# A change to a kernel

A Trainium2 kernel in raw Bass. Each change is traced through the code before it is run; then its result is given, and at the end why.

## The inputs

From the reference program:

~~~python
kernel_name = 'mk_xattn_ffn_d2_seqx_r8_5f6793'
~~~

The reference program's inputs, by name, type and shape:

~~~text
x: float32 [2, 256, 512]
ctx_4096: float32 [2, 512, 512]
mask_BxSxS2_ff0: float32 [2, 256, 512]
L0_xattn_x1_scale: float32 [1]
L0_xattn_x1_zp: float32 [1]
L0_xattn_x2_scale: float32 [1]
L0_xattn_x2_zp: float32 [1]
L0_ffn_w_gate: float32 [1376, 512]
L0_ffn_w_up: float32 [1376, 512]
L0_ffn_w_down: float32 [512, 1376]
L1_xattn_wq: float32 [512, 4096]
L1_xattn_wk: float32 [512, 1024]
L1_xattn_wv: float32 [512, 1024]
L1_xattn_wo: float32 [4096, 512]
L1_ffn_gate_w: float32 [1376, 512]
L1_ffn_up_w: float32 [1376, 512]
L1_ffn_down_w: float32 [512, 1376]
L1_ffn_gate_scale: float32 []
L1_ffn_up_scale: float32 []
L1_ffn_down_scale: float32 []
~~~

## The kernel

This version passes the check below. Parts that the changes do not touch are left out, as marked.

~~~python
from contextlib import ExitStack
import numpy as np
import concourse.bass as bass
from concourse import mybir
ALU = mybir.AluOpType
ACT = mybir.ActivationFunctionType
AX = mybir.AxisListType
F32 = mybir.dt.float32
F32R = mybir.dt.float32r
BF16 = mybir.dt.bfloat16
FP8 = mybir.dt.float8e4
U32 = mybir.dt.uint32
U16 = mybir.dt.uint16
I32 = mybir.dt.int32
P = 128
BATCH, SEQ, D, CTX = 2, 256, 512, 512
TOK = BATCH * SEQ
NT = TOK // P
KD = D // P
CTOK = BATCH * CTX
NCT = CTOK // P
NH, NKV, DH = 32, 8, 128
INTER = 1376
NI = -(-INTER // P)
IPAD = NI * P
BLK = 32
NMX = 3 * NI
MXT = 4
NFULL = NMX // MXT
NCH = NFULL + 1
CH = MXT * D
# ... lines 32 to 51 stand in the diff
FLOOR = 1.5 * 2.0 ** 20
HALF = 2 * D
NSLOT = 4
NRAW = 3
# ... lines 56 to 58 left out
NTILE = 4
# ... lines 60 to 62 left out
        self.sem, self.n = sem, 0
# ... lines 64 to 66 left out
def after(eng, sem, value):
    if isinstance(value, int) and value <= 0:
        return
    eng.wait_ge(sem, value)
# ... lines 71 to 74 left out
def build(nc, x, ctx_rows, ctx_cols, mask, scalars, ident, rope_k, rope_q, mxw, mxw_last,
          wk, wv, wq, wo, gate_w, up_w, down_w, k_scr, v_scr, out):
    with ExitStack() as ctx:
        def sem(name):
            return ctx.enter_context(nc.semaphore(name))
        def sb(name, shape, dt, scope=ctx):
            return scope.enter_context(nc.sbuf_tensor(name, shape, dt))
        ps = ctx.enter_context(nc.psum_tensor("ps", [P, 8 * 512], F32))
        psb = ps[:].bitcast(BF16)
        def bank(n, cols=512):
            return ps[:, n * 512:n * 512 + cols]
# ... lines 86 to 91 left out
        X = sb("X", [P, NT, D], F32)
        ropeK = sb("ropeK", [P, 2, CTX], F32)
# ... lines 94 to 100 left out
        meanvar = sb("meanvar", [P, NT, 2], F32)
        var_eps = sb("var_eps", [P, NT], F32)
# ... lines 103 to 120 stand in the diff
            rs1 = sb("rs1", [P, 2, NT], F32, a)
            col = sb("col", [P, D], F32, a)
            f6_amax = sb("f6_amax", [P, 64], F32, a)
            f6_e = sb("f6_e", [P, 64], F32, a)
            f6_r = sb("f6_r", [P, 64], F32, a)
            with ExitStack() as b:
# ... lines 127 to 133 stand in the diff
                silu0 = sb("silu0", [P, 2, 512], F32, b)
                int0 = sb("int0", [P, IPAD], F32, b)
                f6 = sb("f6", [P, NT * D], FP8, b)
# ... lines 137 to 152 stand in the diff
            wo_raw = sb("wo_raw", [P, 2, D], F32, a)
# ... lines 154 to 168 stand in the diff
            int1s = sb("int1s", [P, 2, 2, 512], F32R, a)
# ... lines 170 to 181 stand in the diff
        ln_step = sem("ln_step")
        ln_ready = sem("ln_ready")
        quant_step = sem("quant_step")
        q1_ready, q2_ready = sem("q1_ready"), sem("q2_ready")
        q2_scaled, q2_rounded, q2_clipped = sem("q2_scaled"), sem("q2_rounded"), sem("q2_clipped")
        q1_scaled, q1_rounded, q1_clipped = sem("q1_scaled"), sem("q1_rounded"), sem("q1_clipped")
# ... lines 188 to 194 stand in the diff
        k_sums, k_cosed, k_swapped = sem("k_sums"), sem("k_cosed"), sem("k_swapped")
        k_sined, k_roped, k_copied = sem("k_sined"), sem("k_roped"), sem("k_copied")
        key_cosed, key_sined, key_roped = sem("key_cosed"), sem("key_sined"), sem("key_roped")
        k_stored = [sem(f"k_stored{i}") for i in range(NSLOT)]
        k0_stored = sem("k0_stored")
        v_sums, v_copied = sem("v_sums"), sem("v_copied")
        v_stored = [sem(f"v_stored{i}") for i in range(NSLOT)]
# ... lines 202 to 224 left out
        g1_sums, u1_sums, silu1_ready, int1_ready = sem("g1_sums"), sem("u1_sums"), sem("silu1_ready"), sem("int1_ready")
        int1h_ready, int1_split = sem("int1h_ready"), sem("int1_split")
# ... lines 227 to 233 stand in the diff
                rotation += [("l", 0, 0), ("l", 0, 1), ("l", 0, 2)]
            if i == L0_AT:
                rotation += [("l", 1, 0), ("l", 1, 1), ("l", 1, 2)]
# ... lines 237 to 247 stand in the diff
                return keys_out(i, j)
            if kind == "v":
                return v_copied, VALUES.index((i, j)) + 1
            if kind == "q":
# ... lines 252 to 255 left out
        def _(sp):
            def mx_load(i):
                after(sp, mx_free, 2 * (i - NRAW + 1))
                if i == NFULL:
                    sp.dma_start(mx_raw[:, i % NRAW, 0:D], mxw_last).then_inc(mx_in[i % NRAW], 16)
# ... lines 261 to 268 stand in the diff
                sp.dma_start(k_scr[i, b], k_st[:, slot]).then_inc(k_stored[slot], 16)
            def value_store(i, n):
                seq = VALUES.index((i, n))
                sp.wait_ge(v_copied, seq + 1)
                sp.dma_start(v_scr[4 * n:4 * n + 4, :, i].rearrange("g p c -> p g c"),
                             v_st[:, seq % NSLOT].rearrange("p (g c) -> p g c", g=4)).then_inc(v_stored[seq % NSLOT], 16)
            def stores(units):
                for kind, i, j in units:
                    if kind == "k":
# ... lines 278 to 319 stand in the diff
                sp.wait_ge(k_stored[slot], 16 * ((9 - slot + NSLOT - 1) // NSLOT))
                sp.wait_ge(v_stored[slot], 16 * 2 * NCT // NSLOT)
# ... lines 322 to 341 left out
            def unit(U, u, g):
# ... lines 343 to 355 left out
            sp.dma_start(mask_sb[:], mask.rearrange("(t p) c -> p t c", p=P)).then_inc(mask_in, 16)
# ... lines 357 to 363 stand in the diff
                key_store(i, b)
            sp.wait_ge(ffn0_done, NT)
            for U in range(4):
                unit(U, U, 0)
                if U == 0:
                    key_store(*LATE_KEYS[4])
            for slot in range(NSLOT):
                sp.wait_ge(k_stored[slot], 16 * ((2 * NKV - 2 - slot + NSLOT - 1) // NSLOT))
            with sp.Fori(1, NKV - 1) as g:
                for u in range(4):
                    unit(4 * g + u, u, g)
# ... lines 375 to 393 left out
        def _(pe):
            mm = nc.tensor.matmul
# ... lines 396 to 400 left out
            def turn_quantised(turn):
                for h in range(2):
                    n = take(("q", turn, h))
                    for k in range(2):
                        for t in range(NT):
                            last = nc.tensor.transpose(bank16(n, HALF)[:, k * TOK + t * P:k * TOK + (t + 1) * P],
                                                       q1[:, t, (2 * h + k) * P:(2 * h + k + 1) * P], idb[:])
                    last.then_inc(q1_turned, 1)
            def attention0(b):
                pe.wait_ge(q2_ready, b + 1)
                n = take(("l", b, 0))
                for k in range(KD):
                    last = mm(bank(n), ones[:], q2[:, 4 * b + k], start=(k == 0), stop=(k == KD - 1))
                last.then_inc(l0_sums, 1)
                for t in range(2):
                    n = take(("l", b, t + 1))
                    for k in range(KD):
                        last = mm(bank(n), q1T[:, k, (2 * b + t) * P:(2 * b + t + 1) * P], q2[:, 4 * b + k], start=(k == 0), stop=(k == KD - 1))
                    last.then_inc(l0_sums, 1)
            def mx_turn(i, h):
                pe.wait_ge(mx_ready, i + 1)
                n = mx_bank(i, h)
                after(pe, mx_kept, 2 * i + h - (0 if i < NFULL - 1 else 1))
                for t in range(1 if i == NFULL else 2):
                    for k in range(KD):
                        lo = t * D + k * P
# ... lines 427 to 447 stand in the diff
            def project_context(units):
# ... lines 449 to 463 stand in the diff
                if 0 < i < NFULL - 1:
# ... lines 465 to 480 left out
            def gate_up_slice(t, c):
# ... lines 482 to 485 left out
                for m in range(2):
                    for k in range(KD):
                        last = mm(bank(4 + 2 * (n % 2) + m, w).rearrange("p (t c) -> p t c", c=P), q1T[:, k, t * P:(t + 1) * P],
                                  WT[:, m * NI + lo:m * NI + hi, k * P:(k + 1) * P], start=(k == 0), stop=(k == KD - 1))
                last.then_inc(gu_sums, 1)
# ... lines 491 to 493 left out
            def turn_inter(t):
                pe.wait_ge(intq_ready, t + 1)
                after(pe, intT_ready, t)
                for c in range(NI):
                    last = nc.tensor.transpose(bank16(0, IPAD)[:, c * P:(c + 1) * P], int_q[:, t % 2, c * P:(c + 1) * P], idb[:])
                last.then_inc(intq_turned, 1)
# ... lines 500 to 506 stand in the diff
                        pe.wait_ge(ffn0_done, 3)
# ... lines 508 to 511 left out
                key_part(i, b, LATE_BANK[n], parts)
            def down(t):
                pe.wait_ge(intT_ready, t + 1)
                if t == 1:
                    pe.wait_ge(*keys_out(*LATE_KEYS[0]))
                after(pe, ffn0_done, t - 1)
                for c in range(NI):
                    last = mm(bank(2 + t % 2), int_T[:, t % 2, c * P:(c + 1) * P], WT[:, 2 * NI + c], start=(c == 0), stop=(c == NI - 1))
# ... lines 520 to 546 left out
            def turn_rows():
                for t in range(NT):
                    if t == NT - 1:
                        late_keys(3, range(KD))
                    pe.wait_ge(ln_ready, 2 * NT + t + 1)
                    for k in range(KD):
# ... lines 553 to 562 stand in the diff
                    return
# ... lines 564 to 569 left out
                if isinstance(U, int) and n == 1:
                    pe.wait_ge(*keys_out(*LATE_KEYS[3]))
                cols = slice(b * SEQ + (j % 2) * P, b * SEQ + (j % 2) * P + P)
                three(bank(j % 2), [qt[:, pair, hh, s, cols] for s in range(2)], [kt[:, s, b] for s in range(2)],
                      True, True).then_inc(scores, 1)
            def turn_probs(U, u, j):
# ... lines 576 to 583 left out
                for k in range(4):
                    last = nc.tensor.transpose(bank(2 + i % 2)[:, k * P:(k + 1) * P], prob[:, i, k * P:(k + 1) * P], idf[:])
                last.then_inc(p_turned, 1)
            def weigh(U, u, j, g):
# ... lines 588 to 596 left out
                last = three(bank(4 + v % 2), [vt[:, s, b, k] for s in range(2)], [pT[:, v % 2, s, k] for s in range(2)],
# ... lines 598 to 600 left out
            def query(U, u, j):
# ... lines 602 to 604 left out
                if j == 1:
                    pe.wait_ge(wq_split, H + 1)
                    first = isinstance(H, int) and H <= 2
# ... lines 608 to 663 left out
            def gate_up1_batch(c, b):
                pe.wait_ge(fw_split, 2 * c + 1)
                cols = slice(b * SEQ, (b + 1) * SEQ)
                for m, done in ((0, g1_sums), (1, u1_sums)):
                    for k in range(KD):
                        if c == 0 and m == 0:
                            pe.wait_ge(xtl_ready, KD + 2 * b + k // 2 + 1)
                        last = three(bank(2 * m + c)[:, cols], [fw[c][:, m, s, k * P:(k + 1) * P] for s in range(2)],
# ... lines 672 to 674 left out
            def gate_up1(c, p):
                pe.wait_ge(fw_split, 2 * c + 1)
                after(pe, int1_ready, c - 1)
                for m, done in ((0, g1_sums), (1, u1_sums)):
                    for k in range(KD):
                        last = three(bank(2 * m + p), [fw[p][:, m, s, k * P:(k + 1) * P] for s in range(2)],
                                     [xt_again[:, s, k] for s in range(2)], k == 0, k == KD - 1)
                    last.then_inc(done, 1)
            def down1(c, p):
                pe.wait_ge(fw_split, 2 * c + 2)
                pe.wait_ge(int1_split, c + 1)
                for t in range(NT):
                    last = three(bank(4 + t), [int1s[:, p, s, t * P:(t + 1) * P] for s in range(2)],
# ... lines 688 to 703 left out
        def _(act):
            copy = nc.scalar.copy
            def keep_quantised(turn):
                for h in range(2):
                    act.wait_ge(q1_turned, 2 * turn + h + 1)
                    copy(q1T[:, 2 * h:2 * h + 2].rearrange("p k c -> p (k c)"), bank16(rotating(("q", turn, h)), HALF)).then_inc(q1T_ready, 1)
# ... lines 710 to 726 stand in the diff
                copy(k_own[:, b], bank(n)).then_inc(k_copied, 1)
            def copy_values(i, h):
                seq = VALUES.index((i, h))
                act.wait_ge(v_sums, seq + 1)
                slot = seq % NSLOT
                after(act, v_stored[slot], 16 * (seq // NSLOT))
                copy(v_st[:, slot], bank(rotating(("v", i, h)))).then_inc(v_copied, 1)
            def mx_keep(i, h):
                n = 1 if i == NFULL else 2
                act.wait_ge(mx_turned, 2 * i + h + 1)
                copy(WT[:, MXT * i + 2 * h:MXT * i + 2 * h + n].rearrange("p t c -> p (t c)"), bank16(mx_bank(i, h), n * D)).then_inc(mx_kept, 1)
            def mx_lift(i, h):
                n = D if i == NFULL else HALF
                act.wait_ge(mx_scaled, i + 1)
                after(act, mx_free, 2 * (i - 1) + h + 1)
                lo = LIFT_BANK[h] * 512
                nc.scalar.activation(ps[:, lo:lo + n], mx_raw[:, i % NRAW, h * HALF:h * HALF + n], ACT.Abs, scale=LIFT).then_inc(mx_lifted, 1)
            def rows_scale():
                rows = xhat[:].rearrange("p t d -> p (t d)")
                act.wait_ge(ln_ready, NT)
                act.wait_ge(scal_step, 8)
                nc.scalar.activation(rows, rows, ACT.Identity, bias=sc[:, 1:2], scale=sx[:, 0:1]).then_inc(q1_scaled, 1)
                act.wait_ge(q1_scaled, 1)
                nc.scalar.activation(rows, rows, ACT.Identity, bias=sx[:, 6:7]).then_inc(q1_rounded, 1)
# ... lines 751 to 754 left out
            def context_scale(b):
# ... lines 756 to 758 left out
                act.wait_ge(q2_scaled, b + 1)
# ... lines 760 to 791 stand in the diff
                    context_scale(0)
                for unit in STEPS[i][0][2 if i == 1 else 1:]:
                    copy_unit(unit)
                if i == NFULL - 1:
                    break
                mx_lift(i + 1, 1)
# ... lines 798 to 800 left out
                copy_unit(STEPS[i][1][0])
                mx_keep(i - 1, 1)
# ... lines 803 to 808 stand in the diff
                n, w = 3 * t + c, widths[c]
                act.wait_ge(gu_sums, n + 1)
                after(act, inter_ready, n - 1)
                nc.scalar.activation(silu0[:, n % 2, 0:w], bank(4 + 2 * (n % 2), w), ACT.Silu).then_inc(silu_ready, 1)
# ... lines 813 to 815 left out
            def keep_inter(t):
# ... lines 817 to 822 stand in the diff
            silu_slice0(1, 0)
# ... lines 824 to 830 left out
            copy_keys(*LATE_KEYS[0])
# ... lines 832 to 866 left out
            def unit(U, u, g):
                for j in range(4):
                    if j == 0 and within(U + 2, NH):
                        H = U + 2
# ... lines 871 to 876 left out
                    if j == 3 and within(U - 2, NUNIT):
                        V = U - 2
# ... lines 879 to 915 left out
            for b in range(BATCH):
                for n in range(2):
                    act.wait_ge(xh_turned, KD + 2 * b + n + 1)
                    copy(xt_again[:, 0, 2 * n:2 * n + 2, b * SEQ:(b + 1) * SEQ],
                         bank(HALF_BANK[b] + n).rearrange("p (k c) -> p k c", k=2)).then_inc(xth_ready, 1)
            silu_slice(0, 0)
            inter_high(0, 0)
            with act.Fori(1, (NI + 1) // 2) as it:
                silu_slice(2 * it - 1, 1)
                inter_high(2 * it - 1, 1)
                silu_slice(2 * it, 0)
# ... lines 927 to 939 stand in the diff
            def scale_out(i):
                pool.wait_ge(mx_rounded, i + 1)
                after(pool, mx_turned, 2 * (i - 1))
                n, p, e = width(i), i % 2, i % NRAW
                tt(blocks(mx_w[:, p, 0:n]), blocks(mx_q[:, p, 0:n]), over(mx_e[:, e, 0:n // BLK], n // BLK), ALU.mult).then_inc(mx_ready, 1)
            def fp6_out(dst, n, turn, done):
                pool.wait_ge(f6_clipped, turn + 1)
                tt(blocks(dst), blocks(f6c[:, 0:n]), over(f6_e[:, 0:n // BLK], n // BLK), ALU.mult).then_inc(done, 1)
            def key_rotate(b):
                if b == 0:
                    pool.wait_ge(rk_in, 16)
                pool.wait_ge(k_swapped, b + 1)
                pool.wait_ge(*keys_out(0, b))
                tt(k_swp[:, b], k_swp[:, b], ropeK[:, 1], ALU.mult).then_inc(k_sined, 1)
                tt(k_own[:, b], k_own[:, b], ropeK[:, 0], ALU.mult).then_inc(k_cosed, 1)
# ... lines 955 to 971 stand in the diff
                nc.gpsimd.tensor_scalar(high, raw, 1.0, 1.0, ALU.mult, ALU.mult).then_inc(h_done, 1)
                pool.wait_ge(h_done, count)
                tt(low, raw, high.bitcast(F32), ALU.subtract).then_inc(l_done, 1)
# ... lines 975 to 980 left out
            def unit(U, u, g):
# ... lines 982 to 1063 left out
        def _(dve):
# ... lines 1065 to 1080 left out
            def standardise(lo, hi):
                dve.wait_ge(ln_step, ln.n)
                var, r, step = var_eps[:, lo:hi], rstd[:, lo:hi], newton[:, lo:hi]
# ... lines 1084 to 1119 left out
            def attention0(b):
                dve.wait_ge(l0_sums, 3 * b + 1)
                ts(col[:], bank(rotating(("l", b, 0))), sx[:, 5:6], sx[:, 2:3], ALU.add, ALU.mult).then_inc(l0_read, 1)
                dve.wait_ge(l0_read, 3 * b + 1)
                for t in range(2):
                    dve.wait_ge(l0_sums, 3 * b + t + 2)
                    stt(xhat[:, 2 * b + t], bank(rotating(("l", b, t + 1))), rs1[:, 1, 2 * b + t:2 * b + t + 1], col[:], ALU.add, ALU.add).then_inc(l0_read, 1)
                dve.wait_ge(l0_read, 3 * b + 3)
                for t in range(2 * b, 2 * b + 2):
                    stt(X[:, t], xhat[:, t], sx[:, 4:5], X[:, t], ALU.mult, ALU.add).then_inc(l0_done, 1)
            def width(i):
                return D if i == NFULL else CH
# ... lines 1132 to 1145 stand in the diff
                lo = LIFT_BANK[h] * 1024
                lifted = psb[:, lo:lo + 2 * n].rearrange("p (n h) -> p n h", h=2)[:, :, 1]
                dve.wait_ge(mx_lifted, 2 * i + h + 1)
                stt(v, lifted, FLOOR, v, ALU.max, ALU.add).then_inc(mx_added, 1)
                dve.wait_ge(mx_added, 2 * i + h + 1)
                after(dve, mx_ready, i - 1)
                stt(mx_q[:, p, h * HALF:h * HALF + n], lifted, FLOOR, v, ALU.max, ALU.subtract).then_inc(mx_free, 1)
            def mx_clip(i):
                p, n = i % 2, width(i)
                dve.wait_ge(mx_free, 2 * i + (1 if i == NFULL else 2))
                ts(mx_q[:, p, 0:n], mx_q[:, p, 0:n], 1.5, -1.5, ALU.min, ALU.max).then_inc(mx_rounded, 1)
            def fp6(src, n):
                m = n // BLK
                chain(f6s, nc.vector.tensor_reduce(f6_amax[:, 0:m], blocks(src), AX.X, ALU.max, apply_absolute_value=True))
                chain(f6s, ts(f6_amax[:, 0:m], f6_amax[:, 0:m], 2.0 ** -100, None, ALU.max))
                chain(f6s, ts(f6_amax[:, 0:m].bitcast(U32), f6_amax[:, 0:m].bitcast(U32), EXP_MASK, None, ALU.bitwise_and))
                chain(f6s, ts(f6_r[:, 0:m].bitcast(I32), f6_amax[:, 0:m].bitcast(I32), -1.0, float(0x7F000000), ALU.mult, ALU.add))
                chain(f6s, ts(f6_r[:, 0:m], f6_r[:, 0:m], 2.0 ** -4, None, ALU.mult))
                chain(f6s, tt(blocks(f6[:, 0:n]), blocks(src), over(f6_r[:, 0:m], m), ALU.mult, saturate=False))
            def fp6_clip(n, earlier):
                m = n // BLK
                for s, count in earlier:
                    after(dve, s, count)
                ts(f6_e[:, 0:m], f6_amax[:, 0:m], 2.0 ** 4, None, ALU.mult)
# ... lines 1170 to 1178 stand in the diff
                if i in (L0_AT, L0_AT + 1):
# ... lines 1180 to 1194 left out
                    fp6(rows(xhat[:]), NT * D)
                    fp6_clip(NT * D, [])
# ... lines 1197 to 1204 stand in the diff
                for c, (lo, hi) in enumerate(bounds):
                    n = 3 * t + c
                    dve.wait_ge(silu_ready, n + 1)
                    tt(int0[:, lo:hi], silu0[:, n % 2, 0:hi - lo], bank(5 + 2 * (n % 2), hi - lo), ALU.mult).then_inc(inter_ready, 1)
# ... lines 1209 to 1236 left out
            def rows_low_again(b):
                cols = slice(b * SEQ, (b + 1) * SEQ)
# ... lines 1239 to 1247 left out
            def unit(U, u, g):
                for j in range(4):
# ... lines 1250 to 1268 left out
                    if j == 0 and within(U + 2, NH):
                        H = U + 2
# ... lines 1271 to 1399 left out
~~~

## The check

Each version is built for the chip and then run in the instruction-level simulator with its race detector on. The run must end, and the outputs must be finite and agree with the reference within bounds. A version can fail by a data race, a semaphore race, a deadlock, NaN or inf, wrong values, a read of memory that it has not written, or a refusal by the build. The simulator fills memory that was never written with NaN and refuses most reads of bytes that still belong to an earlier tile.

## Change 1, to the kernel above

~~~diff
--- before.py
+++ after.py
@@ -32,20 +32,21 @@
 ROW_BANKS = [4, 5, 0, 7]
 HALF_BANK = (0, 4)
 STEPS = (
-    ([("v", 0, 0), ("v", 1, 0), ("v", 2, 0), ("v", 3, 0)], [("k", 0, 1)]),
-    ([("v", 0, 1), ("v", 1, 1), ("k", 1, 0)], [("k", 1, 1)]),
-    ([("v", 2, 1), ("k", 2, 0)], [("v", 3, 1)]),
-    ([("k", 2, 1), ("v", 4, 0)], [("v", 4, 1)]),
-    ([("k", 3, 0), ("k", 3, 1)], [("v", 5, 0)]),
-    ([("v", 5, 1), ("k", 4, 0)], [("k", 4, 1)]),
-    ([("v", 6, 0), ("v", 6, 1)], [("v", 7, 0)]),
-    ([("v", 7, 1), ("k", 5, 0)], []),
+    ([("v", 0, 0), ("v", 1, 0), ("v", 2, 0), ("v", 3, 0)], [("v", 4, 0)]),
+    ([("v", 5, 0), ("v", 6, 0), ("v", 7, 0)], [("v", 0, 1)]),
+    ([("v", 1, 1), ("v", 2, 1)], [("v", 3, 1)]),
+    ([("v", 4, 1), ("v", 5, 1)], [("v", 6, 1)]),
+    ([("v", 7, 1), ("k", 0, 0)], [("k", 1, 0)]),
+    ([("k", 0, 1), ("k", 1, 1)], [("k", 2, 0)]),
+    ([("k", 2, 1), ("k", 3, 0)], [("k", 3, 1)]),
+    ([("k", 4, 0), ("k", 4, 1), ("k", 5, 0)], []),
 )
 LATE_KEYS = ((5, 1), (6, 0), (6, 1), (7, 0), (7, 1))
 LATE_BANK = (3, 6, 2, 1, 3)
 VALUES = [unit[1:] for step in STEPS for part in step for unit in part if unit[0] == "v"]
-KEYS_AT = {1: 2, 2: 3, 4: 4, 5: 5}
+KEYS = [unit[1:] for step in STEPS for part in step for unit in part if unit[0] == "k"] + list(LATE_KEYS)
 Q_AT, L0_AT = 1, 4
+V_LAST = 4
 EXP_MASK = 0x7F800000
 ROUND = 1.5 * 2.0 ** 23
 LIFT = 2.0 ** 22
@@ -103,18 +104,18 @@
         rstd = sb("rstd", [P, NT], F32)
         newton = sb("newton", [P, NT], F32)
         with ExitStack() as a:
-            ctxT = sb("ctxT", [P, KD, CTOK], F32, a)
-            wk_sb = sb("wk_sb", [P, 2, KD, DH], F32, a)
+            ctx_lo = sb("ctx_lo", [P, KD, CTOK], F32R, a)
+            ctxT = ctx_lo[:].bitcast(F32)
+            wk_lo01 = sb("wk_lo01", [P, 2, KD, DH], F32R, a)
             k_st = sb("k_st", [P, NSLOT, CTX], F32, a)
             wv_sb = sb("wv_sb", [P, KD, NKV * DH], F32, a)
             v_st = sb("v_st", [P, NSLOT, 512], F32, a)
             mx_raw = sb("mx_raw", [P, NRAW, CH], F32, a)
             mx_w = sb("mx_w", [P, 2, CH], BF16, a)
             mx_q = sb("mx_q", [P, 2, CH], BF16, a)
-            mx_amax = sb("mx_amax", [P, CH // BLK], F32, a)
+            mx_amax = sb("mx_amax", [P, NRAW, CH // BLK], F32, a)
             mx_e = sb("mx_e", [P, NRAW, CH // BLK], F32, a)
             mx_r = sb("mx_r", [P, NRAW, CH // BLK], F32, a)
-            sb("pad", [P, 64], F32, a)
             WT = sb("WT", [P, NMX, D], BF16, a)
             q1 = sb("q1", [P, NT, D], BF16, a)
             q1T = sb("q1T", [P, KD, TOK], BF16, a)
@@ -127,7 +128,6 @@
                 ctx_f = sb("ctx_f", [P, NCT, D], F32, b)
                 q2 = sb("q2", [P, NCT, D], BF16, b)
             with ExitStack() as b:
-                sb("skip_ctx_f", [P, NCT, D], F32, b)
                 k_swp = sb("k_swp", [P, 2, CTX], F32, b)
                 k_own = sb("k_own", [P, 2, CTX], F32, b)
             with ExitStack() as b:
@@ -137,16 +137,22 @@
                 f6c = sb("f6c", [P, NT * D], BF16, b)
                 int_q = sb("int_q", [P, 2, IPAD], BF16, b)
                 int_T = sb("int_T", [P, 2, IPAD], BF16, b)
+                wk_hi01 = sb("wk_hi01", [P, 2, KD, DH], F32R, b)
+        with ExitStack() as a:
+            sb("skip_ctx_wk_k", [P, KD * CTOK + 2 * KD * DH + NSLOT * CTX], F32, a)
+            ctx_hi = sb("ctx_hi", [P, KD, CTOK], F32R, a)
+            wk_lo23 = sb("wk_lo23", [P, 2, KD, DH], F32R, a)
+            wk_hi23 = sb("wk_hi23", [P, 2, KD, DH], F32R, a)
         with ExitStack() as a:
             wo_sb = sb("wo_sb", [P, 2, 2, 2, D], F32R, a)
             ffn_raw = sb("ffn_raw", [P, 2, 3, D], F32, a)
-            mask_sb = sb("mask_sb", [P, NT, CTX], F32, a)
-            xt = sb("xt", [P, 2, KD, TOK], F32R, a)
+            pT = sb("pT", [P, 2, 2, 4, 512], F32R, a)
+            vt = sb("vt", [P, 2, 2, 4, DH], F32R, a)
             kr = sb("kr", [P, 2, CTX], F32, a)
             kr_swp = sb("kr_swp", [P, 2, CTX], F32, a)
             vr = sb("vr", [P, 2, 4, DH], F32, a)
+            mask_sb = sb("mask_sb", [P, NT, CTX], F32, a)
             kt = sb("kt", [P, 2, 2, CTX], F32R, a)
-            vt = sb("vt", [P, 2, 2, 4, DH], F32R, a)
             wq_raw = sb("wq_raw", [P, 2, KD, DH], F32, a)
             wq_sb = sb("wq_sb", [P, 2, 2, KD, DH], F32R, a)
             ropeQ = sb("ropeQ", [P, 2, SEQ], F32, a)
@@ -154,15 +160,14 @@
             oT = sb("oT", [P, 2, 2, 512], F32R, a)
             q_cos = sb("q_cos", [P, TOK], F32, a)
             q_swp = sb("q_swp", [P, TOK], F32, a)
-            pT = sb("pT", [P, 2, 2, 4, 512], F32R, a)
+            xt = sb("xt", [P, 2, KD, TOK], F32R, a)
             prob = sb("prob", [P, NTILE, CTX], F32, a)
             qt = sb("qt", [P, 2, 2, 2, TOK], F32R, a)
             nmax = sb("nmax", [P, NTILE], F32, a)
             rsum = sb("rsum", [P, NTILE], F32, a)
             rinv = sb("rinv", [P, NTILE], F32, a)
         with ExitStack() as a:
-            sb("skip_raw_mask", [P, 8 * D + 6 * D + NT * CTX], F32, a)
-            xt_again = sb("xt_again", [P, 2, KD, TOK], F32R, a)
+            sb("skip_wo_raw_p_v", [P, 8 * D + 6 * D + 16 * 512 + 4 * 4 * DH], F32, a)
             fw_odd = sb("fw_odd", [P, 3, 2, D], F32R, a)
             silu1 = sb("silu1", [P, 2, 512], F32, a)
             int1 = sb("int1", [P, 2, 512], F32, a)
@@ -170,12 +175,17 @@
             fw_even = sb("fw_even", [P, 3, 2, D], F32R, a)
             fw = (fw_even, fw_odd)
             res = sb("res", [P, NT, D], F32, a)
+            sb("skip_o_q", [P, 5 * 512], F32, a)
+            xt_again = sb("xt_again", [P, 2, KD, TOK], F32R, a)
         x_in, id_in, sc_in = sem("x_in"), sem("id_in"), sem("sc_in")
         ctx_in = [sem(f"ctx_in{i}") for i in range(2)]
-        ctxT_in = [sem(f"ctxT_in{i}") for i in range(2)]
-        wv_in = [sem(f"wv_in{i}") for i in range(2)]
+        ctxT0_in = [sem(f"ctxT0_in{k}") for k in range(KD)]
+        wv0_in = [sem(f"wv0_in{k}") for k in range(KD)]
+        ctxT1_in, wv1_in = sem("ctxT1_in"), sem("wv1_in")
+        ctx_high, ctx_split = sem("ctx_high"), sem("ctx_split")
+        wk_high, wk_split = sem("wk_high"), sem("wk_split")
         rk_in = sem("rk_in")
-        wk_in = [sem(f"wk_in{i}") for i in range(2)]
+        wk_in = [sem(f"wk_in{i}") for i in range(4)]
         mx_in = [sem(f"mx_in{i}") for i in range(NRAW)]
         consts_ready = sem("consts_ready")
         scal_step = sem("scal_step")
@@ -188,7 +198,8 @@
         q1_turned, q1T_ready = sem("q1_turned"), sem("q1T_ready")
         l0_sums, l0_read = sem("l0_sums"), sem("l0_read")
         l0_done = sem("l0_done")
-        mxa_step, mx_lifted, mx_added = sem("mxa_step"), sem("mx_lifted"), sem("mx_added")
+        mx_peak, mx_expo = sem("mx_peak"), sem("mx_expo")
+        mx_lifted, mx_added = sem("mx_lifted"), sem("mx_added")
         mx_scale, mx_scaled, mx_rounded = sem("mx_scale"), sem("mx_scaled"), sem("mx_rounded")
         mx_free = sem("mx_free")
         mx_ready, mx_turned, mx_kept = sem("mx_ready"), sem("mx_turned"), sem("mx_kept")
@@ -227,7 +238,7 @@
         d1_sums, res_ready, stored = sem("d1_sums"), sem("res_ready"), sem("stored")
         rotation = []
         for i in range(NFULL):
-            rotation += STEPS[i][0] + STEPS[i][1]
+            rotation += STEPS[i][0][1 if i == 0 else 0:] + STEPS[i][1]
             if i == Q_AT:
                 rotation += [("q", 0, 0), ("q", 0, 1)]
             if i == L0_AT - 1:
@@ -237,11 +248,18 @@
         rotation += [("q", 1, 0), ("q", 1, 1)]
         place = {unit: n for n, unit in enumerate(rotation)}
         def rotating(unit):
+            if unit == ("v", 0, 0):
+                return 0
             return ROTATE[place[unit] % len(ROTATE)]
         def mx_bank(i, h):
             return 2 if i in (NFULL - 2, NFULL - 1) and h == 1 else 0
         def keys_out(i, b):
-            return k_copied, 2 * i + b + 1
+            return k_copied, KEYS.index((i, b)) + 1
+        def keys_summed(i, b):
+            return k_sums, KEYS.index((i, b)) + 1
+        def wk_parts(i):
+            low, high = (wk_lo01, wk_hi01) if i % 4 < 2 else (wk_lo23, wk_hi23)
+            return high[:, i % 2], low[:, i % 2]
         def drained(unit):
             kind, i, j = unit
             if kind == "k":
@@ -261,8 +279,9 @@
                 else:
                     sp.dma_start(mx_raw[:, i % NRAW], mxw[i]).then_inc(mx_in[i % NRAW], 16)
             def k_load(i):
-                after(sp, k_sums, 2 * (i - 1))
-                sp.dma_start(wk_sb[:, i % 2], wk[i]).then_inc(wk_in[i % 2], 16)
+                if i >= 4:
+                    sp.wait_ge(*keys_summed(i - 4, 1))
+                sp.dma_start(wk_parts(i)[1].bitcast(F32), wk[i]).then_inc(wk_in[i % 4], 16)
             def key_store(i, b):
                 slot = (2 * i + b - 2) % NSLOT
                 sp.wait_ge(*keys_out(i, b))
@@ -278,42 +297,50 @@
                         key_store(i, j)
                     else:
                         value_store(i, j)
-            def ctxT_load(b):
-                sp.dma_start(ctxT[:, :, b * CTX:(b + 1) * CTX], ctx_cols[:, b * CTX:(b + 1) * CTX].rearrange("(k p) c -> p k c", p=P)).then_inc(ctxT_in[b], 16)
-            def wv_load(n):
-                sp.dma_start(wv_sb[:, :, n * 512:(n + 1) * 512],
-                             wv[:, n * 512:(n + 1) * 512].rearrange("(k p) c -> p k c", p=P)).then_inc(wv_in[n], 16)
+            def slice_load(k):
+                sp.dma_start(ctxT[:, k, 0:CTX], ctx_cols[k * P:(k + 1) * P, 0:CTX]).then_inc(ctxT0_in[k], 16)
+                sp.dma_start(wv_sb[:, k, 0:512], wv[k * P:(k + 1) * P, 0:512]).then_inc(wv0_in[k], 16)
             def ctx_load(b):
                 rows = slice(b * CTX, (b + 1) * CTX)
                 sp.dma_start(ctx_f[:, 4 * b:4 * b + 4], ctx_rows[rows, :].rearrange("(t p) d -> p t d", p=P)).then_inc(ctx_in[b], 16)
-            k_load(0)
-            ctxT_load(0)
             sp.dma_start(X[:], x.rearrange("(t p) d -> p t d", p=P)).then_inc(x_in, 16)
+            slice_load(0)
             sp.dma_start(sc[:], scalars).then_inc(sc_in, 16)
-            wv_load(0)
+            slice_load(1)
             mx_load(0)
+            slice_load(2)
+            slice_load(3)
             mx_load(1)
             sp.dma_start(idf[:], ident).then_inc(id_in, 16)
-            ctxT_load(1)
-            sp.dma_start(ropeK[:], rope_k).then_inc(rk_in, 16)
-            wv_load(1)
+            sp.dma_start(ctxT[:, :, CTX:CTOK], ctx_cols[:, CTX:CTOK].rearrange("(k p) c -> p k c", p=P)).then_inc(ctxT1_in, 16)
             mx_load(2)
-            k_load(1)
             ctx_load(0)
+            sp.dma_start(wv_sb[:, :, 512:1024], wv[:, 512:1024].rearrange("(k p) c -> p k c", p=P)).then_inc(wv1_in, 16)
             stores(STEPS[0][0])
             mx_load(NRAW)
             ctx_load(1)
+            k_load(0)
+            k_load(1)
+            sp.dma_start(ropeK[:], rope_k).then_inc(rk_in, 16)
+            stores(STEPS[0][1])
             for i in range(1, NFULL):
-                if i in KEYS_AT:
-                    k_load(KEYS_AT[i])
                 if i + NRAW <= NFULL:
                     mx_load(i + NRAW)
-                if i == 1:
+                if i == V_LAST + 1:
+                    for slot in range(NSLOT):
+                        sp.wait_ge(v_stored[slot], 16 * 2 * NCT // NSLOT)
+                    k_load(2)
+                    k_load(3)
+                stores([unit for part in STEPS[i] for unit in part if unit[:2] != ("k", 0)])
+                if i == V_LAST + 1:
+                    k_load(4)
+                    k_load(5)
+                if i == V_LAST + 2:
                     for b in range(2):
                         sp.wait_ge(k_roped, b + 1)
                         sp.dma_start(k_scr[0, b], k_own[:, b]).then_inc(k0_stored, 16)
-                stores(STEPS[i][0] + STEPS[i][1])
-            k_load(6)
+                    k_load(6)
+            k_load(7)
             sp.wait_ge(mx_turned, 2 * NFULL + 1)
             sp.wait_ge(k0_stored, 32)
             for slot in range(NSLOT):
@@ -357,7 +384,6 @@
             keys_load(0, 1)
             values_load(0, 0)
             values_load(0, 1)
-            k_load(7)
             wq_load(2, 0)
             wq_load(3, 1)
             for i, b in LATE_KEYS[:4]:
@@ -427,21 +453,35 @@
                         last = nc.tensor.transpose(bank16(n, HALF)[:, lo:lo + P],
                                                    mx_w[:, i % 2, h * HALF + lo:h * HALF + lo + P], idb[:])
                 last.then_inc(mx_turned, 1)
+            def three(out_ap, left, right, first, final):
+                mm(out_ap, left[0], right[0], start=first, stop=False)
+                mm(out_ap, left[0], right[1], start=False, stop=False)
+                return mm(out_ap, left[1], right[0], start=False, stop=final)
             def key_part(i, b, n, parts):
+                pe.wait_ge(wk_split, i + 1)
+                high, low = wk_parts(i)
+                cols = slice(b * CTX, (b + 1) * CTX)
                 for k in parts:
-                    last = mm(bank(n), wk_sb[:, i % 2, k], ctxT[:, k, b * CTX:(b + 1) * CTX], start=(k == 0), stop=(k == KD - 1))
+                    if (i, b) in ((0, 0), (0, 1)) and k % 2 == 0:
+                        pe.wait_ge(ctx_split, 2 * b + k // 2 + 1)
+                    last = three(bank(n), [high[:, k], low[:, k]], [ctx_hi[:, k, cols], ctx_lo[:, k, cols]], k == 0, k == KD - 1)
                 if parts[-1] == KD - 1:
                     last.then_inc(k_sums, 1)
-            def keys(i, b, n):
-                pe.wait_ge(wk_in[i % 2], 16 * (i // 2 + 1))
-                if i == 0:
-                    pe.wait_ge(ctxT_in[b], 16)
-                key_part(i, b, n, range(KD))
+            def first_values():
+                units = STEPS[0][0]
+                for k in range(KD):
+                    pe.wait_ge(ctxT0_in[k], 16)
+                    pe.wait_ge(wv0_in[k], 16)
+                    for unit in units:
+                        i = unit[1]
+                        last = mm(bank(rotating(unit)), ctxT[:, k, i * P:(i + 1) * P], wv_sb[:, k, 0:512], start=(k == 0), stop=(k == KD - 1))
+                        if k == KD - 1:
+                            last.then_inc(v_sums, 1)
             def values(i, h, n):
-                if VALUES.index((i, h)) in (0, 4):
-                    pe.wait_ge(wv_in[h], 16)
-                if i == 4:
-                    pe.wait_ge(ctxT_in[1], 16)
+                if (i, h) == (0, 1):
+                    pe.wait_ge(wv1_in, 16)
+                if (i, h) == (4, 0):
+                    pe.wait_ge(ctxT1_in, 16)
                 for k in range(KD):
                     last = mm(bank(n), ctxT[:, k, i * P:(i + 1) * P], wv_sb[:, k, h * 512:(h + 1) * 512], start=(k == 0), stop=(k == KD - 1))
                 last.then_inc(v_sums, 1)
@@ -449,15 +489,16 @@
                 for kind, i, j in units:
                     n = take((kind, i, j))
                     if kind == "k":
-                        keys(i, j, n)
+                        key_part(i, j, n, range(KD))
                     else:
                         values(i, j, n)
-            keys(0, 0, 0)
+            first_values()
             for i in range(NFULL):
-                project_context(STEPS[i][0])
+                if i > 0:
+                    project_context(STEPS[i][0])
                 if i == 1:
                     pe.wait_ge(consts_ready, 2)
-                    pe.wait_ge(*keys_out(0, 0))
+                    pe.wait_ge(v_copied, 1)
                 if 0 < i < NFULL - 1:
                     mx_turn(i - 1, 0)
                 project_context(STEPS[i][1])
@@ -500,7 +541,6 @@
             def late_keys(n, parts):
                 i, b = LATE_KEYS[n]
                 if parts[0] == 0:
-                    pe.wait_ge(wk_in[i % 2], 16 * (i // 2 + 1))
                     if n == 1:
                         pe.wait_ge(inter_ready, 3 * NT)
                     if n == 2:
@@ -553,10 +593,6 @@
                         last = nc.tensor.transpose(bank(ROW_BANKS[k])[:, t * P:(t + 1) * P], xhat[:, t, k * P:(k + 1) * P], idf[:])
                         if t == NT - 1:
                             last.then_inc(xh_turned, 1)
-            def three(out_ap, left, right, first, final):
-                mm(out_ap, left[0], right[0], start=first, stop=False)
-                mm(out_ap, left[0], right[1], start=False, stop=False)
-                return mm(out_ap, left[1], right[0], start=False, stop=final)
             turn_rows()
             def score(U, u, j, g):
                 if not within(U, NUNIT):
@@ -710,17 +746,15 @@
             def key_bank(i, b):
                 if (i, b) in LATE_KEYS:
                     return LATE_BANK[LATE_KEYS.index((i, b))]
-                if (i, b) == (0, 0):
-                    return 0
                 return rotating(("k", i, b))
             def copy_keys(i, b):
-                act.wait_ge(k_sums, 2 * i + b + 1)
+                act.wait_ge(*keys_summed(i, b))
                 seq = 2 * i + b - 2
                 slot = seq % NSLOT
                 after(act, k_stored[slot], 16 * (seq // NSLOT))
                 copy(k_st[:, slot], bank(key_bank(i, b))).then_inc(k_copied, 1)
             def swap(b):
-                act.wait_ge(k_sums, b + 1)
+                act.wait_ge(*keys_summed(0, b))
                 n = key_bank(0, b)
                 copy(k_swp[0:64, b], ps[64:128, n * 512:(n + 1) * 512])
                 copy(k_swp[64:128, b], ps[0:64, n * 512:(n + 1) * 512]).then_inc(k_swapped, 1)
@@ -760,32 +794,42 @@
                 nc.scalar.activation(rows, rows, ACT.Identity, bias=sx[:, 6:7]).then_inc(q2_rounded, 1)
             def context_keep(b):
                 act.wait_ge(q2_clipped, b + 1)
-                if b == 0:
-                    act.wait_ge(k0_stored, 32)
                 nc.scalar.activation(q2[:, 4 * b:4 * b + 4].rearrange("p t d -> p (t d)"), ctx_f[:, 4 * b:4 * b + 4].rearrange("p t d -> p (t d)"),
                                      ACT.Identity, bias=sx[:, 7:8]).then_inc(q2_ready, 1)
             def copy_unit(unit):
                 kind, i, j = unit
-                if kind == "k":
+                if kind == "k" and i == 0:
+                    swap(j)
+                elif kind == "k":
                     copy_keys(i, j)
                 else:
                     copy_values(i, j)
-            swap(0)
+            def context_high(b):
+                act.wait_ge(v_sums, NCT * (b + 1))
+                cols = slice(b * CTX, (b + 1) * CTX)
+                for k in range(0, KD, 2):
+                    copy(ctx_hi[:, k:k + 2, cols], ctxT[:, k:k + 2, cols]).then_inc(ctx_high, 1)
+            def weights_high(i):
+                high, low = wk_parts(i)
+                act.wait_ge(wk_in[i % 4], 16 * (i // 4 + 1))
+                copy(high, low.bitcast(F32)).then_inc(wk_high, 1)
+            rows_scale()
+            mx_lift(0, 0)
+            mx_lift(0, 1)
             copy_values(0, 0)
             copy_values(1, 0)
-            mx_lift(0, 0)
-            mx_lift(0, 1)
-            rows_scale()
-            copy_values(2, 0)
             act.wait_ge(id_in, 16)
             copy(idb[:], idf[:]).then_inc(consts_ready, 1)
             mx_lift(1, 0)
+            copy_values(2, 0)
+            mx_lift(1, 1)
             copy_values(3, 0)
-            mx_lift(1, 1)
-            swap(1)
             rows_keep()
+            copy_values(4, 0)
             for i in range(1, NFULL):
                 copy_unit(STEPS[i][0][0])
+                if i == V_LAST:
+                    context_high(1)
                 mx_lift(i + 1, 0)
                 if i == 1:
                     copy_unit(STEPS[i][0][1])
@@ -803,6 +847,20 @@
                 if i == Q_AT:
                     keep_quantised(0)
                     context_scale(1)
+                if i == V_LAST - 2:
+                    context_high(0)
+                if i == V_LAST - 1:
+                    weights_high(0)
+                    weights_high(1)
+                if i == V_LAST:
+                    weights_high(2)
+                if i == V_LAST + 1:
+                    weights_high(3)
+                    weights_high(4)
+                if i == V_LAST + 2:
+                    weights_high(5)
+            weights_high(6)
+            weights_high(7)
             keep_quantised(1)
             widths = [512, 512, 384]
             def silu_slice0(t, c):
@@ -817,6 +875,7 @@
                 act.wait_ge(intq_turned, t + 1)
                 after(act, down_sums, t - 1)
                 copy(int_T[:, t % 2], bank16(0, IPAD)).then_inc(intT_ready, 1)
+            act.wait_ge(k0_stored, 32)
             silu(0)
             mx_keep(NFULL - 2, 0)
             mx_keep(NFULL - 2, 1)
@@ -927,13 +986,20 @@
                 inter_high(2 * it, 0)
         @block.gpsimd
         def _(pool):
-            tt = nc.gpsimd.tensor_tensor
+            tt, ts = nc.gpsimd.tensor_tensor, nc.gpsimd.tensor_scalar
             blocks = lambda ap: ap.rearrange("p (n b) -> p n b", b=BLK)
             over = lambda ap, n: ap.unsqueeze(2).to_broadcast([P, n, BLK])
             nc.gpsimd.memset(ones[:], 1.0).then_inc(consts_ready, 1)
             def width(i):
                 return D if i == NFULL else CH
+            def exponents(i):
+                n, p = width(i) // BLK, i % NRAW
+                pool.wait_ge(mx_peak, i + 1)
+                ts(mx_e[:, p, 0:n].bitcast(U32), mx_amax[:, p, 0:n].bitcast(U32), EXP_MASK, 0x80000000, ALU.bitwise_and, ALU.bitwise_or).then_inc(mx_expo, 1)
+                pool.wait_ge(mx_expo, i + 1)
+                ts(mx_r[:, p, 0:n].bitcast(I32), mx_e[:, p, 0:n].bitcast(I32), -1.0, -(2.0 ** 24), ALU.mult, ALU.add).then_inc(mx_scale, 1)
             def scale_in(i):
+                exponents(i)
                 pool.wait_ge(mx_scale, i + 1)
                 n, p = width(i), i % NRAW
                 tt(blocks(mx_raw[:, p, 0:n]), blocks(mx_raw[:, p, 0:n]), over(mx_r[:, p, 0:n // BLK], n // BLK), ALU.mult).then_inc(mx_scaled, 1)
@@ -955,17 +1021,42 @@
                 pool.wait_ge(k_sined, b + 1)
                 pool.wait_ge(k_cosed, b + 1)
                 tt(k_own[:, b], k_own[:, b], k_swp[:, b], ALU.add).then_inc(k_roped, 1)
+            def context_low(b):
+                if b == 0:
+                    pool.wait_ge(v_sums, VALUES.index((3, 1)) + 1)
+                cols = slice(b * CTX, (b + 1) * CTX)
+                for k in range(0, KD, 2):
+                    pool.wait_ge(ctx_high, 2 * b + k // 2 + 1)
+                    tt(ctx_lo[:, k:k + 2, cols], ctxT[:, k:k + 2, cols], ctx_hi[:, k:k + 2, cols].bitcast(F32), ALU.subtract).then_inc(ctx_split, 1)
+            def weights_low(i):
+                high, low = wk_parts(i)
+                pool.wait_ge(wk_high, i + 1)
+                tt(low, low.bitcast(F32), high.bitcast(F32), ALU.subtract).then_inc(wk_split, 1)
             scale_in(0)
             scale_in(1)
-            key_rotate(0)
             for i in range(NFULL):
                 if i + 2 <= NFULL:
                     scale_in(i + 2)
                 if i == L0_AT + 2:
                     fp6_out(q1[:].rearrange("p t d -> p (t d)"), NT * D, 0, q1_ready)
                 scale_out(i)
-                if i == 0:
+                if i == V_LAST - 2:
+                    context_low(0)
+                if i == V_LAST - 1:
+                    weights_low(0)
+                    context_low(1)
+                    weights_low(1)
+                if i == V_LAST:
+                    weights_low(2)
+                    key_rotate(0)
+                if i == V_LAST + 1:
+                    weights_low(3)
+                    weights_low(4)
                     key_rotate(1)
+                if i == V_LAST + 2:
+                    weights_low(5)
+            weights_low(6)
+            weights_low(7)
             scale_out(NFULL)
             def split(high, low, raw, h_done, l_done, count):
                 pool.sem_inc(pool_past_wait, 1)
@@ -1132,14 +1223,8 @@
             def mx_peaks(i):
                 p, n = i % NRAW, width(i)
                 dve.wait_ge(mx_in[p], 16 * (i // NRAW + 1))
-                nc.vector.tensor_reduce(mx_amax[:, 0:n // BLK], blocks(mx_raw[:, p, 0:n]), AX.X, ALU.max, apply_absolute_value=True).then_inc(mxa_step, 1)
-            def mx_exponents(i):
-                p, m = i % NRAW, width(i) // BLK
-                after(dve, mx_ready, i - NRAW + 1)
-                dve.wait_ge(mxa_step, 2 * i + 1)
-                ts(mx_e[:, p, 0:m].bitcast(U32), mx_amax[:, 0:m].bitcast(U32), EXP_MASK, 0x80000000, ALU.bitwise_and, ALU.bitwise_or).then_inc(mxa_step, 1)
-                dve.wait_ge(mxa_step, 2 * i + 2)
-                ts(mx_r[:, p, 0:m].bitcast(I32), mx_e[:, p, 0:m].bitcast(I32), -1.0, -(2.0 ** 24), ALU.mult, ALU.add).then_inc(mx_scale, 1)
+                after(dve, mx_scale, i - NRAW + 1)
+                nc.vector.tensor_reduce(mx_amax[:, p, 0:n // BLK], blocks(mx_raw[:, p, 0:n]), AX.X, ALU.max, apply_absolute_value=True).then_inc(mx_peak, 1)
             def mx_round(i, h):
                 p, n = i % 2, D if i == NFULL else HALF
                 v = mx_raw[:, i % NRAW, h * HALF:h * HALF + n]
@@ -1170,9 +1255,7 @@
                 ts(f6c[:, 0:n], f6[:, 0:n], 7.5 / 64, -7.5 / 64, ALU.min, ALU.max).then_inc(f6_clipped, 1)
             quantise_rows()
             mx_peaks(0)
-            mx_exponents(0)
             mx_peaks(1)
-            mx_exponents(1)
             for i in range(NFULL):
                 mx_round(i, 0)
                 mx_round(i, 1)
@@ -1197,8 +1280,6 @@
                 if i == NFULL - 1:
                     mx_round(NFULL, 0)
                 mx_clip(i)
-                if i + 2 <= NFULL:
-                    mx_exponents(i + 2)
             mx_clip(NFULL)
             bounds = [(0, 512), (512, 1024), (1024, IPAD)]
             def inter_products(t):
~~~

### Trace

1. Hunks in order.
- STEPS, VALUES and KEYS: values now run first and keys from step 4. KEYS_AT goes, V_LAST = 4 arrives.
- Scope a: `ctxT` becomes a bitcast of F32R `ctx_lo`. `wk_sb` becomes `wk_lo01`. `mx_amax` gets NRAW slots and `pad` goes.
- `skip_ctx_f` goes. `wk_hi01` is added. An overlay holds `ctx_hi`, `wk_lo23`, `wk_hi23`.
- Attention scope: `pT` and `vt` move ahead of `kr`, while `mask_sb` and `xt` move back. The FFN1 overlay follows.
- Semaphores: ctxT0_in, wv0_in, ctx_high, ctx_split, wk_high, wk_split, mx_peak, mx_expo, wk_in[4].
- Rotation, `rotating`, `keys_out`, SP load order, PE `three`/`key_part`/`first_values`, ACT high copies, Pool exponents and low parts, DVE peaks.

2. Key counts. KEYS is (0,0),(1,0),(0,1),(1,1),(2,0),(2,1),(3,0),(3,1),(4,0),(4,1),(5,0), then the late five. PE and ACT walk STEPS in that order, and both `swap` and `copy_keys` increment k_copied once. For i≥1 the sequence 2i+b-2 stays monotone, so the slot waits match. SP's sum `(9 - slot + 3)//4` counts (1,0) to (5,0), nine stores. These counts agree.

3. Overlay of `ctx_hi`, in floats: ctx_lo 0-4096, wk_lo01 -5120, k_st -7168, wv_sb -11264, v_st -13312. The skip is 4096+1024+2048 = 7168, so ctx_hi lies exactly on wv_sb, and wk_lo23/wk_hi23 exactly on v_st. `context_high(0)` waits v_sums 8, when wv half 0 is dead. `context_high(1)` waits 16. `context_low(0)` waits v_sums index(3,1)+1 = 12, so every value read of batch 0 is over. `k_load(2)` waits v_stored 64 per slot, four stores each. That overlay is ordered.

4. Could the new waits close a cycle? Pool at i=3 blocks in `context_low(1)` on ACT's `context_high(1)` at i=4, which needs PE's v(7,1). PE's i=3 turns need mx_ready 3, issued earlier. ACT's `weights_high(2)` at the end of i=4 needs SP at i=5, behind `mx_load(8)` with mx_free 12. That needs mx_round(5), hence lift(5,0) and lift(5,1), both earlier in ACT's i=4, plus mx_ready 4 from Pool's scale_out(3). At i=5 SP's `k_load(4)` needs keys_summed(0,1), which PE gives with wk_split 2. At i=6 `k_load(6)` needs (2,1), with wk_split 3. No cycle shows in the printed lines.

5. wk reuse: `k_load(4)` overwrites wk_lo01[0] after both keys of i=0. wk_hi01[0] is rewritten by `weights_high(4)`, which waits wk_in[0] 32 and inherits that order.

6. Scope b: ctx_f 0-4096, q2 -6144; k_swp and k_own 0-2048, exactly ctx_f of batch 0. swap(0) waits k_sums, after PE's attention0(0) waited q2_ready 1, hence after context_keep(0). silu0 and int0 lie on k_swp/k_own, and `act.wait_ge(k0_stored, 32)` before silu(0) covers that. silu0 1024, int0 1408, f6 512, f6c 1024, int_q 1408 and int_T 1408 put wk_hi01 at 6784, past q2.

7. MX chain. mx_amax has three slots, and `after(dve, mx_scale, i - NRAW + 1)` guards reuse. mx_e reuse is on Pool itself: exponents(i+2) follows scale_out(i-1) in its queue, with no wait for mx_ready i between them. `tensor_scalar` with bitwise_and/or on gpsimd is new. The Trainium skill does not say whether Pool takes these ops, so a refusal stays open but unsupported.

8. Attention scope, new offsets: wo_sb 0-4096, ffn_raw -7168, pT (16*512) -15360, vt -17408, kr -18432, kr_swp -19456, vr -20480, mask_sb -22528, kt -24576, wq_raw -25600, wq_sb -27648, ropeQ -28160.
Scope a: mx_raw 13312-19456, mx_w -21504, mx_q -23552, three 192-float arrays -24128, then WT (33*512 BF16 = 8448 floats) 24128-32576. Each WT tile is 256 floats.
So kt covers WT's first 448 floats, wq_raw covers tiles 1 to 5, wq_sb tiles 5 to 13, and ropeQ tiles 13 to 15.

9. Was this so before? Old: mask_sb 7168-9216, xt -13312, kr, kr_swp, vr -16384, kt -18432, vt -20480, wq_raw -21504, wq_sb -23552, ropeQ -24064. Old WT began at 23552+64+192+192+64 = 24064, thanks to `pad`. Nothing up to ropeQ touched WT, while mx_w and mx_q were dead after mx_turned.

10. When is wq_raw written? SP waits `mx_turned, 2 * NFULL + 1`, k0_stored, k_stored and v_stored, then loads mask_sb, keys and values, then `wq_load(2, 0)` and `wq_load(3, 1)`, all ahead of `sp.wait_ge(ffn0_done, NT)`. Heads 0 and 1 must fill the same two slots sooner. The body of `wq_load` and those first calls are left out. On the printed path, mx_turned says that mx_w has been read, and it covers what PE issued before its last turn. It orders nothing against the later calls of `gate_up_slice`, which reads `WT[:, m * NI + lo:m * NI + hi, ...]` for tiles 0 to 21 during all of FFN0. A DMA over tiles 1 to 5 is then unordered with those PE reads.

11. Could a hidden wait cover it? A reuse wait for heads 2 and 3 would count the splits of heads 0 and 1, which write wq_sb, itself on WT now. The diff adds no FFN0 wait at those loads. The old `pad` aligning WT to the end of ropeQ suits loads made while WT lives. The finding stands, with the hidden lines as its uncertainty.

12. mask_sb (20480-22528) and kr/vr fall on mx_raw, mx_w and mx_q. mx_turned 17 implies the last mx_w read and, through mx_ready, the mx_q reads. These are fine.

13. FFN1 overlay: skip 17408; fw_odd -20480 over kr/kr_swp/vr; silu1, int1 -22528 over mask; int1s over kt; fw_even over wq; res -29696; skip 2560 to 32256, which is xt. Consistent.

14. Space: the scope peak is about 43144 floats = 172576 bytes, plus small shared tensors. It appears to fit.

15. Weighing: the projection reorder looks sound. The moved wq_raw, wq_sb and ropeQ land on live WT while FFN0 reads it, with only mx_turned before the loads. The forecast is a data race on WT; a Pool bitwise refusal ranks behind it, being unsupported.

Verdict before the run: it fails with a data race (chance of passing: 36 in 100).

### Result

The version was refused by the build.

~~~text
AssertionError: tensor_scalar on nc.gpsimd: op0=bitwise_and and op1=bitwise_or must each be one of bypass, add, subtract, mult, max, min, is_equal, is_gt, is_ge, is_le, is_lt, the Pool engine's TENSOR_SCALAR op set (neuron-cc: NCC_IXCG966 "Instruction engine check failed (Pool)"; a bit-vector op pair is a Vector-engine-only form there, NCC_IBIR766). not_equal and the bit-vector ops run on nc.vector.tensor_scalar; divide, pow, mod and abs_max on neither engine's tensor_scalar
  line 987, in build: @block.gpsimd
  line 1035, in _: scale_in(0)
  line 1002, in scale_in: exponents(i)
  line 998, in exponents: ts(mx_e[:, p, 0:n].bitcast(U32), mx_amax[:, p, 0:n].bitcast(U32), EXP_MASK, 0x80000000, ALU.bitwise_and, ALU.bitwise_or).then_inc(mx_expo, 1)
~~~

## Trying a fix

The message refuses `tensor_scalar on nc.gpsimd` with op0=bitwise_and and op1=bitwise_or, since bit-vector pairs are outside Pool's TENSOR_SCALAR set. Step 7 raised this case but left it open. The change moved both exponent operations from the Vector engine into Pool's `exponents`; its first `ts`, which masks `mx_amax` into `mx_e`, is the fault, met at `scale_in(0)`. The second uses mult and add, both listed. A repair can run only the bit pair on the Vector engine, after `mx_peak`, and raise `mx_expo` for Pool. It also needs the old wait on `mx_ready` i - NRAW + 1 against `scale_out`, which reads `mx_e`. The old call places keep the order after `mx_clip(i)`. No other printed Pool call uses a bit operation.

~~~diff
--- before.py
+++ after.py
@@ -995,6 +995,4 @@
             def exponents(i):
                 n, p = width(i) // BLK, i % NRAW
-                pool.wait_ge(mx_peak, i + 1)
-                ts(mx_e[:, p, 0:n].bitcast(U32), mx_amax[:, p, 0:n].bitcast(U32), EXP_MASK, 0x80000000, ALU.bitwise_and, ALU.bitwise_or).then_inc(mx_expo, 1)
                 pool.wait_ge(mx_expo, i + 1)
                 ts(mx_r[:, p, 0:n].bitcast(I32), mx_e[:, p, 0:n].bitcast(I32), -1.0, -(2.0 ** 24), ALU.mult, ALU.add).then_inc(mx_scale, 1)
@@ -1226,4 +1224,9 @@
                 after(dve, mx_scale, i - NRAW + 1)
                 nc.vector.tensor_reduce(mx_amax[:, p, 0:n // BLK], blocks(mx_raw[:, p, 0:n]), AX.X, ALU.max, apply_absolute_value=True).then_inc(mx_peak, 1)
+            def mx_exponents(i):
+                p, m = i % NRAW, width(i) // BLK
+                after(dve, mx_ready, i - NRAW + 1)
+                dve.wait_ge(mx_peak, i + 1)
+                ts(mx_e[:, p, 0:m].bitcast(U32), mx_amax[:, p, 0:m].bitcast(U32), EXP_MASK, 0x80000000, ALU.bitwise_and, ALU.bitwise_or).then_inc(mx_expo, 1)
             def mx_round(i, h):
                 p, n = i % 2, D if i == NFULL else HALF
@@ -1256,5 +1259,7 @@
             quantise_rows()
             mx_peaks(0)
+            mx_exponents(0)
             mx_peaks(1)
+            mx_exponents(1)
             for i in range(NFULL):
                 mx_round(i, 0)
@@ -1281,4 +1286,6 @@
                     mx_round(NFULL, 0)
                 mx_clip(i)
+                if i + 2 <= NFULL:
+                    mx_exponents(i + 2)
             mx_clip(NFULL)
             bounds = [(0, 512), (512, 1024), (1024, IPAD)]
~~~

Pool keeps only mult and add, so the refusal should go. `mx_expo` rises once per chunk, and the wait of `mx_exponents(i + 2)` for `mx_ready` i is met by `scale_out(i - 1)`, which stands ahead of the step's new Pool waits. The int32 mult and add on Pool is untried. The larger risk is the hidden second fault of steps 8 to 11, `wq_raw`, `wq_sb` and `ropeQ` on live `WT`, likely a race unless left-out lines order it. Chance of passing: 50 in 100.

The patched version was refused by the build.

~~~text
DOES NOT COMPILE: [INTERNAL_ERROR] [NCC_INLA001] Unhandled exception with message: === BIR verification failed ===
Reason: Instruction output is consumed by FP32r matmult I-582 but is not rounded to FP32r
Instruction: I-53
Opcode: DMACopy
Instruction Source: (DMACopy: I-53)Source Kernel "kernel:"File "kernel.py",line 301
Output index: 0
Argument AP:
Access Pattern: [[4096,128],[1,512]]
Offset: 0
Memory Location: {ctx_lo}@SB<0,38304>(128x16384)#Internal DebugInfo: <ctx_lo||[128, 4, 1024]>
[cut]
~~~

### A second try, on top of the first

The bit-operation refusal is gone; another fault that it hid now shows, in a message that is cut. The verifier names DMACopy I-53 into `ctx_lo`, consumed by FP32r matmult I-582 without rounding. The access of 512 elements at offset 0 fits `slice_load(0)`, which writes through `ctxT`, only a bitcast of the F32R tensor. `context_low` rounds later, but the verifier still ties the DMA to `ctx_lo`. `k_load` has the same slip through `wk_lo01` and `wk_lo23`. Raw loads need F32 tensors of their own at the same addresses, as other overlays have. Subtraction then writes the F32R ones. Steps 8 to 11 also found `wq_raw`, `wq_sb` and `ropeQ` on `WT` tiles 1 to 15; `gu_sums` at 3 * NT ends those reads, so SP waits there.

~~~diff
--- before.py
+++ after.py
@@ -105,7 +105,6 @@
         newton = sb("newton", [P, NT], F32)
         with ExitStack() as a:
-            ctx_lo = sb("ctx_lo", [P, KD, CTOK], F32R, a)
-            ctxT = ctx_lo[:].bitcast(F32)
-            wk_lo01 = sb("wk_lo01", [P, 2, KD, DH], F32R, a)
+            ctxT = sb("ctxT", [P, KD, CTOK], F32, a)
+            wk_arrived01 = sb("wk_arrived01", [P, 2, KD, DH], F32, a)
             k_st = sb("k_st", [P, NSLOT, CTX], F32, a)
             wv_sb = sb("wv_sb", [P, KD, NKV * DH], F32, a)
@@ -139,4 +138,10 @@
                 int_T = sb("int_T", [P, 2, IPAD], BF16, b)
                 wk_hi01 = sb("wk_hi01", [P, 2, KD, DH], F32R, b)
+        with ExitStack() as a:
+            ctx_lo = sb("ctx_lo", [P, KD, CTOK], F32R, a)
+            wk_lo01 = sb("wk_lo01", [P, 2, KD, DH], F32R, a)
+        with ExitStack() as a:
+            sb("skip_ctx_wk_k_wv", [P, 2 * KD * CTOK + 2 * KD * DH + NSLOT * CTX], F32, a)
+            wk_arrived23 = sb("wk_arrived23", [P, 2, KD, DH], F32, a)
         with ExitStack() as a:
             sb("skip_ctx_wk_k", [P, KD * CTOK + 2 * KD * DH + NSLOT * CTX], F32, a)
@@ -261,4 +266,6 @@
             low, high = (wk_lo01, wk_hi01) if i % 4 < 2 else (wk_lo23, wk_hi23)
             return high[:, i % 2], low[:, i % 2]
+        def wk_arrived(i):
+            return (wk_arrived01 if i % 4 < 2 else wk_arrived23)[:, i % 2]
         def drained(unit):
             kind, i, j = unit
@@ -282,5 +289,5 @@
                 if i >= 4:
                     sp.wait_ge(*keys_summed(i - 4, 1))
-                sp.dma_start(wk_parts(i)[1].bitcast(F32), wk[i]).then_inc(wk_in[i % 4], 16)
+                sp.dma_start(wk_arrived(i), wk[i]).then_inc(wk_in[i % 4], 16)
             def key_store(i, b):
                 slot = (2 * i + b - 2) % NSLOT
@@ -342,4 +349,5 @@
                     k_load(6)
             k_load(7)
+            sp.wait_ge(gu_sums, 3 * NT)
             sp.wait_ge(mx_turned, 2 * NFULL + 1)
             sp.wait_ge(k0_stored, 32)
@@ -813,5 +821,5 @@
                 high, low = wk_parts(i)
                 act.wait_ge(wk_in[i % 4], 16 * (i // 4 + 1))
-                copy(high, low.bitcast(F32)).then_inc(wk_high, 1)
+                copy(high, wk_arrived(i)).then_inc(wk_high, 1)
             rows_scale()
             mx_lift(0, 0)
@@ -1030,5 +1038,5 @@
                 high, low = wk_parts(i)
                 pool.wait_ge(wk_high, i + 1)
-                tt(low, low.bitcast(F32), high.bitcast(F32), ALU.subtract).then_inc(wk_split, 1)
+                tt(low, wk_arrived(i), high.bitcast(F32), ALU.subtract).then_inc(wk_split, 1)
             scale_in(0)
             scale_in(1)
~~~

Every DMA target among the key operands is now a plain F32 tensor, and only rounded subtractions write `ctx_lo` and the low weights, so the verifier should pass. Offsets stay: 0, 4096 and 11264 floats, with no new space. The `gu_sums` wait at 12 orders the later loads behind the gate and up reads of `WT`; it would deadlock if a left-out Pool step in FFN0 needs those loads first. Exactness of Pool's int32 step is also untested. Chance of passing: 50 in 100.

The patched version passed the check.

The run confirms both repairs for the build and the simulator, though the patched version was not run on a chip. Moving the bit pair cures the first refusal. Separating the tensors ends the second, but only in what the verifier sees: the DMAs, copies and subtractions touch the same addresses in the same order as before, and the subtractions already wrote FP32r. The `gu_sums` wait was not tested alone, and it rests on steps 8 to 11, where the body of `wq_load` is left out. Neither refusal needs it, and it also holds back the loads of the mask, keys and values, whose tensors lie off `WT`.

## Why change 1 failed

The rule for the first refusal comes from its message: a Pool `tensor_scalar` takes only the listed arithmetic and comparison ops. Before the change the bit pair stood in the DVE's `mx_exponents`, and the Trainium skill's page on raw-bit mode describes exact AND and OR for the Vector engine.

The second refusal has its own rule. A DMA from a kernel input into a tensor that an FP32r matmul reads has to round to FP32r, and the verifier judged the DMA by the tensor it writes, although a rounded subtraction overwrites those bytes before the key matmuls. Before the change `ctxT` and `wk_sb` were plain F32 tensors and the key matmuls read them as F32, so the rule did not apply. The printed `wq_raw` and `wq_sb` already keep a raw F32 tensor and its F32R parts apart.

On a chip. The build refuses this version, so no program exists and nothing reaches a chip.

The trace in hindsight. Step 7 reached the exact instruction, `tensor_scalar` with a bitwise pair on gpsimd, and then called a refusal unsupported. Step 15 ranked it behind a race that only a built program can show. The side before the change kept the pair on the Vector engine, so the move was printed, and that was a reason to ask whether Pool accepts the pair before weighing a race.

Step 1 also listed `ctxT` as a bitcast of F32R `ctx_lo` without asking who writes it. SP's DMA does, unrounded, while the key matmuls read the F32R tensor. Step 15 therefore called the projection reorder sound while the second refusal stood in it.

The race of steps 8 to 11 was never shown by a run, and the wq loads' own waits are left out. Its sums recount correctly: `WT` starts at float 24128, while `wq_raw`, `wq_sb` and `ropeQ` run from 24576 to 28160. The patched version keeps that overlap and waits for `gu_sums` 12 before the printed loads, so its pass does not tell whether they raced without the wait.

To carry over. When a change moves an instruction to another engine, check each ALU op against what that engine accepts: for a Pool `tensor_scalar`, a bitwise pair is refused while `mult`/`add` is accepted. When operands become FP32r, check every writer of their tensors, DMAs through a bitcast included. Settle what the build accepts before weighing a race, since a refused version never runs.
